# Hand-synchronised RWKV block and top-1 MoE layer with two post-layernorms, software-pipelined over 512-token chunks on five engines

A Trainium2 kernel in raw Bass, reviewed for correctness before it was run.

## The reference

~~~python
import numpy as np
import jax
import jax.numpy as jnp
def _softmax(x, axis=-1):
    return jax.nn.softmax(x, axis=axis)
def _gelu(x):
    return jax.nn.gelu(x, approximate=True)
def _silu(x):
    return jax.nn.silu(x)
def _sigmoid(x):
    return jax.nn.sigmoid(x)
def _layernorm(x, axis=-1, eps=1e-05):
    m = jnp.mean(x, axis=axis, keepdims=True)
    v = jnp.var(x, axis=axis, keepdims=True)
    return (x - m) / jnp.sqrt(v + eps)
def _scatter_add(tgt, idx, src, axis=0):
    return tgt.at[idx].add(src)
def _segment_sum(src, seg, n):
    return jax.ops.segment_sum(src, seg, n)
kernel_name = 'mk_seq_postln_d1_jaxref_r8_4c72c0'
def setup_inputs(seed: int=0):
    np.random.seed(seed)
    _w = jnp.asarray
    def _L0_attn_setup():
        import jax, jax.numpy as jnp
        import numpy as np
        LN_EPS = 1e-05
        NEG_INF = -1e+38
        def _layer_norm(x, g, b):
            mu = x.mean(-1, keepdims=True)
            var = ((x - mu) ** 2).mean(-1, keepdims=True)
            return (x - mu) * jax.lax.rsqrt(var + LN_EPS) * g + b
        def _wkv(w, u, k, v):
            B, T, C = k.shape
            kt = jnp.swapaxes(k, 0, 1)
            vt = jnp.swapaxes(v, 0, 1)
            aa0 = jnp.zeros((B, C), k.dtype)
            bb0 = jnp.zeros((B, C), k.dtype)
            pp0 = jnp.full((B, C), NEG_INF, k.dtype)
            def step(carry, inp):
                aa, bb, pp = carry
                kk, vv = inp
                p = jnp.maximum(pp, u + kk)
                e1 = jnp.exp(pp - p)
                e2 = jnp.exp(u + kk - p)
                y = (e1 * aa + e2 * vv) / (e1 + e2)
                p2 = jnp.maximum(pp + w, w + kk)
                e1u = jnp.exp(pp + w - p2)
                e2u = jnp.exp(w + kk - p2)
                aa2 = e1u * aa + e2u * vv
                bb2 = e1u + e2u
                pp2 = p2 + jnp.log(bb2)
                return ((aa2, bb2, pp2), y)
            _, ys = jax.lax.scan(step, (aa0, bb0, pp0), (kt, vt))
            return jnp.swapaxes(ys, 0, 1)
        def _shift(h):
            return jnp.pad(h[:, :-1, :], ((0, 0), (1, 0), (0, 0)))
        key = jax.random.key(seed)
        B, T, C = (8, 256, 128)
        ks = jax.random.split(key, 12)
        s = 0.02
        return {'x': jax.random.normal(ks[0], (B, T, C), jnp.float32), 'time_decay': jax.random.normal(ks[1], (C,), jnp.float32) * 0.01, 'time_first': jax.random.normal(ks[2], (C,), jnp.float32) * 0.01, 'w_tk': jax.random.normal(ks[3], (C, C), jnp.float32) * s, 'w_tv': jax.random.normal(ks[4], (C, C), jnp.float32) * s, 'w_tr': jax.random.normal(ks[5], (C, C), jnp.float32) * s, 'w_ck': jax.random.normal(ks[6], (C, 4 * C), jnp.float32) * s, 'w_cv': jax.random.normal(ks[7], (4 * C, C), jnp.float32) * s, 'w_cr': jax.random.normal(ks[8], (C, C), jnp.float32) * s, 'ln1_g': jnp.ones((C,), jnp.float32), 'ln1_b': jnp.zeros((C,), jnp.float32), 'ln2_g': jnp.ones((C,), jnp.float32), 'ln2_b': jnp.zeros((C,), jnp.float32), 'mix_k': jnp.ones((1, 1, C), jnp.float32), 'mix_v': jnp.ones((1, 1, C), jnp.float32), 'mix_r': jnp.ones((1, 1, C), jnp.float32), 'cmix_k': jnp.ones((1, 1, C), jnp.float32), 'cmix_r': jnp.ones((1, 1, C), jnp.float32)}
    _L0_attn_in = _L0_attn_setup()
    def _L0_ffn_setup():
        import jax, jax.numpy as jnp
        import numpy as np
        key = jax.random.key(seed)
        ks = jax.random.split(key, 4)
        B, T, M, E, F = (4, 256, 128, 8, 512)
        hidden_states = jax.random.normal(ks[0], (B, T, M), dtype=jnp.float32)
        wg = jax.random.normal(ks[1], (M, E), dtype=jnp.float32) * (1.0 / np.sqrt(M))
        w1 = jax.random.normal(ks[2], (E, M, F), dtype=jnp.float32) * (1.0 / np.sqrt(M))
        b1 = jnp.zeros((E, F), dtype=jnp.float32)
        w2 = jax.random.normal(ks[3], (E, F, M), dtype=jnp.float32) * (1.0 / np.sqrt(F))
        b2 = jnp.zeros((E, M), dtype=jnp.float32)
        return {'hidden_states': hidden_states, 'wg': wg, 'w1': w1, 'b1': b1, 'w2': w2, 'b2': b2}
    _L0_ffn_in = _L0_ffn_setup()
    _d = {'L0_attn_x': _L0_attn_in['x'], 'L0_attn_time_decay': _L0_attn_in['time_decay'], 'L0_attn_time_first': _L0_attn_in['time_first'], 'L0_attn_w_tk': _L0_attn_in['w_tk'], 'L0_attn_w_tv': _L0_attn_in['w_tv'], 'L0_attn_w_tr': _L0_attn_in['w_tr'], 'L0_attn_w_ck': _L0_attn_in['w_ck'], 'L0_attn_w_cv': _L0_attn_in['w_cv'], 'L0_attn_w_cr': _L0_attn_in['w_cr'], 'L0_attn_ln1_g': _L0_attn_in['ln1_g'], 'L0_attn_ln1_b': _L0_attn_in['ln1_b'], 'L0_attn_ln2_g': _L0_attn_in['ln2_g'], 'L0_attn_ln2_b': _L0_attn_in['ln2_b'], 'L0_attn_mix_k': _L0_attn_in['mix_k'], 'L0_attn_mix_v': _L0_attn_in['mix_v'], 'L0_attn_mix_r': _L0_attn_in['mix_r'], 'L0_attn_cmix_k': _L0_attn_in['cmix_k'], 'L0_attn_cmix_r': _L0_attn_in['cmix_r'], 'L0_ffn_wg': _L0_ffn_in['wg'], 'L0_ffn_w1': _L0_ffn_in['w1'], 'L0_ffn_b1': _L0_ffn_in['b1'], 'L0_ffn_w2': _L0_ffn_in['w2'], 'L0_ffn_b2': _L0_ffn_in['b2']}
    _x0 = _d['L0_attn_x']
    _d['L0_attn_x'] = jax.random.normal(jax.random.fold_in(jax.random.key(seed), 1), (2, 2048, 128), dtype=_x0.dtype)
    del _x0
    return _d
def reference(L0_attn_x, L0_attn_time_decay, L0_attn_time_first, L0_attn_w_tk, L0_attn_w_tv, L0_attn_w_tr, L0_attn_w_ck, L0_attn_w_cv, L0_attn_w_cr, L0_attn_ln1_g, L0_attn_ln1_b, L0_attn_ln2_g, L0_attn_ln2_b, L0_attn_mix_k, L0_attn_mix_v, L0_attn_mix_r, L0_attn_cmix_k, L0_attn_cmix_r, L0_ffn_wg, L0_ffn_w1, L0_ffn_b1, L0_ffn_w2, L0_ffn_b2):
    def _L0_attn_ref(x, time_decay, time_first, w_tk, w_tv, w_tr, w_ck, w_cv, w_cr, ln1_g, ln1_b, ln2_g, ln2_b, mix_k, mix_v, mix_r, cmix_k, cmix_r):
        import jax, jax.numpy as jnp
        import numpy as np
        LN_EPS = 1e-05
        NEG_INF = -1e+38
        def _layer_norm(x, g, b):
            mu = x.mean(-1, keepdims=True)
            var = ((x - mu) ** 2).mean(-1, keepdims=True)
            return (x - mu) * jax.lax.rsqrt(var + LN_EPS) * g + b
        def _wkv(w, u, k, v):
            B, T, C = k.shape
            kt = jnp.swapaxes(k, 0, 1)
            vt = jnp.swapaxes(v, 0, 1)
            aa0 = jnp.zeros((B, C), k.dtype)
            bb0 = jnp.zeros((B, C), k.dtype)
            pp0 = jnp.full((B, C), NEG_INF, k.dtype)
            def step(carry, inp):
                aa, bb, pp = carry
                kk, vv = inp
                p = jnp.maximum(pp, u + kk)
                e1 = jnp.exp(pp - p)
                e2 = jnp.exp(u + kk - p)
                y = (e1 * aa + e2 * vv) / (e1 + e2)
                p2 = jnp.maximum(pp + w, w + kk)
                e1u = jnp.exp(pp + w - p2)
                e2u = jnp.exp(w + kk - p2)
                aa2 = e1u * aa + e2u * vv
                bb2 = e1u + e2u
                pp2 = p2 + jnp.log(bb2)
                return ((aa2, bb2, pp2), y)
            _, ys = jax.lax.scan(step, (aa0, bb0, pp0), (kt, vt))
            return jnp.swapaxes(ys, 0, 1)
        def _shift(h):
            return jnp.pad(h[:, :-1, :], ((0, 0), (1, 0), (0, 0)))
        h = _layer_norm(x, ln1_g, ln1_b)
        hp = _shift(h)
        xk = h * mix_k + hp * (1.0 - mix_k)
        xv = h * mix_v + hp * (1.0 - mix_v)
        xr = h * mix_r + hp * (1.0 - mix_r)
        k = xk @ w_tk
        v = xv @ w_tv
        r = jax.nn.sigmoid(xr @ w_tr)
        y = _wkv(time_decay, time_first, k, v)
        x = x + r * y
        h2 = _layer_norm(x, ln2_g, ln2_b)
        hp2 = _shift(h2)
        ck = h2 * cmix_k + hp2 * (1.0 - cmix_k)
        cr = h2 * cmix_r + hp2 * (1.0 - cmix_r)
        kk = jnp.square(jax.nn.relu(ck @ w_ck))
        x = x + jax.nn.sigmoid(cr @ w_cr) * (kk @ w_cv)
        return x
    def _L0_ffn_ref(hidden_states, wg, w1, b1, w2, b2):
        import jax, jax.numpy as jnp
        import numpy as np
        B, T, M = hidden_states.shape
        E = wg.shape[1]
        S = B * T
        MIN_CAPACITY = 4
        C = max((S + E - 1) // E, MIN_CAPACITY)
        x = hidden_states.reshape(S, M)
        logits = x @ wg
        gates = jax.nn.softmax(logits, axis=-1)
        idx = jnp.argmax(gates, axis=-1)
        mask1 = jax.nn.one_hot(idx, E, dtype=gates.dtype)
        l_aux = jnp.sum(gates.mean(0) * mask1.mean(0)) * E
        locations1 = jnp.cumsum(mask1, axis=0) - 1.0
        mask1 = mask1 * (locations1 < C)
        gates1_s = jnp.sum(gates * mask1, axis=1)
        loc_s = jnp.sum(locations1 * mask1, axis=1).astype(jnp.int32)
        loc_sc = jax.nn.one_hot(loc_s, C, dtype=gates.dtype)
        combine_weights = jnp.einsum('se,sc->sec', gates1_s[:, None] * mask1, loc_sc)
        dispatch_mask = (combine_weights > 0).astype(x.dtype)
        dispatched = jnp.einsum('sec,sm->ecm', dispatch_mask, x)
        h = jax.nn.gelu(jnp.einsum('ecm,emf->ecf', dispatched, w1) + b1[:, None, :])
        expert_out = jnp.einsum('ecf,efm->ecm', h, w2) + b2[:, None, :]
        out = jnp.einsum('sec,ecm->sm', combine_weights, expert_out)
        return out.reshape(B, T, M)
    x = L0_attn_x
    x = _layernorm(x + _L0_attn_ref(x, L0_attn_time_decay, L0_attn_time_first, L0_attn_w_tk, L0_attn_w_tv, L0_attn_w_tr, L0_attn_w_ck, L0_attn_w_cv, L0_attn_w_cr, L0_attn_ln1_g, L0_attn_ln1_b, L0_attn_ln2_g, L0_attn_ln2_b, L0_attn_mix_k, L0_attn_mix_v, L0_attn_mix_r, L0_attn_cmix_k, L0_attn_cmix_r), axis=-1)
    x = _layernorm(x + _L0_ffn_ref(x, L0_ffn_wg, L0_ffn_w1, L0_ffn_b1, L0_ffn_w2, L0_ffn_b2), axis=-1)
    return x
_drawn_inputs = setup_inputs
def setup_inputs(seed=0):
    import zlib
    import numpy as np
    out = dict(_drawn_inputs(seed))
    spreads = {'L0_attn_ln1_g': (1.0, 0.2),
     'L0_attn_ln1_b': (0.0, 0.1),
     'L0_attn_ln2_g': (1.0, 0.6),
     'L0_attn_ln2_b': (0.0, 0.586),
     'L0_attn_mix_k': (1.0, 0.6),
     'L0_attn_mix_v': (1.0, 0.588),
     'L0_attn_mix_r': (1.0, 0.6),
     'L0_attn_cmix_k': (1.0, 0.6),
     'L0_attn_cmix_r': (1.0, 0.6),
     'L0_ffn_b1': (0.0, 0.334),
     'L0_ffn_b2': (0.0, 0.1)}
    factors = {'L0_attn_time_first': 200.0, 'L0_attn_w_ck': 2.828, 'L0_attn_w_cr': 6.385}
    for name, (base, spread) in spreads.items():
        noise = np.random.default_rng([zlib.crc32(name.encode()), seed]).standard_normal(out[name].shape)
        drawn = base * np.exp(spread * noise) if base else spread * noise
        out[name] = jnp.asarray(drawn.astype(out[name].dtype))
    for name, factor in factors.items():
        out[name] = (out[name] * factor).astype(out[name].dtype)
    return out
~~~

## The kernel

A first version; none has passed the check yet.

The kernel runs the whole layer in raw Bass. An RWKV time-mix and channel-mix feed a layernorm, a capacity-limited top-1 MoE with scatter dispatch, and a final layernorm. The recurrence becomes three hardware scans per chunk: a running max, a rescaled sum and the value accumulator. Each sigmoid is written as a tanh. Eight chunks pass through nine stages, each with a fixed lag from `STAGES`, so every engine works on several chunks at once. All ordering is by explicit semaphores, and eight PSUM banks are time-shared.

~~~python
from contextlib import ExitStack
import concourse.bass as bass
from concourse import mybir
ALU = mybir.AluOpType
ACT = mybir.ActivationFunctionType
AX = mybir.AxisListType
F32 = mybir.dt.float32
BF16 = mybir.dt.bfloat16
U32 = mybir.dt.uint32
P = 128
LN_EPS = 1e-05
NEG_INF = -1e38
BIG = 3e38
W_, U_, G1, B1, G2, B2, MK, MV, MR, CK, CR = range(11)
NVEC = 11
def rwkv_moe_kernel(nc, x, time_decay, time_first, w_tk, w_tv, w_tr, w_ck, w_cv, w_cr,
                    ln1_g, ln1_b, ln2_g, ln2_b, mix_k, mix_v, mix_r, cmix_k, cmix_r,
                    wg, w1, b1, w2, b2, out):
    B, T, C = x.shape
    E, _, F = w1.shape
    N = B * T
    TILE = P
    CH = 512
    TPC = CH // TILE
    NCH = N // CH
    CPB = T // CH
    FB = F // P
    CAP = (N + E - 1) // E
    SPE = CAP // TILE
    ROW = C + 2
    GATE, TOK = C, C + 1
    TRASH = E * CAP
    assert C == P and CAP == CH and F == 4 * P
    xf = x.rearrange("b (k j p) c -> (b k) p j c", p=TILE, j=TPC)
    of = out.rearrange("b (k j p) c -> (b k) p j c", p=TILE, j=TPC)
    out_rows = out.rearrange("b t c -> (b t) c")
    disp = nc.dram_tensor("disp", [TRASH + N, ROW], F32, kind="Internal").ap()
    disp_t = disp[0:TRASH, :].rearrange("(e j p) r -> e p j r", p=TILE, j=SPE)
    with ExitStack() as ctx:
        def sb(name, shape, dt=F32):
            return ctx.enter_context(nc.sbuf_tensor(name, shape, dt))
        def sem(name):
            return ctx.enter_context(nc.semaphore(name))
        def bank(name):
            return ctx.enter_context(nc.psum_tensor(name, [P, 512], F32))
        ps_k, ps_vr, ps_ta, ps_tb = bank("ps_k"), bank("ps_vr"), bank("ps_ta"), bank("ps_tb")
        ps_h = [bank("ps_h0"), bank("ps_h1")]
        ps_cv, ps_cr = bank("ps_cv"), bank("ps_cr")
        x_sb = sb("x_sb", [P, NCH, TPC, C])
        vrows = sb("vrows", [NVEC + E * FB, P])
        vcol = sb("vcol", [P, NVEC + E * FB])
        wt_sb = sb("wt_sb", [P, 4, C])
        wm_sb = sb("wm_sb", [P, 4, 2, C])
        wck_sb = sb("wck_sb", [P, F])
        wcv_sb = sb("wcv_sb", [P, FB, C])
        wg_sb = sb("wg_sb", [P, E])
        w1_sb = sb("w1_sb", [P, E, F])
        w2_sb = sb("w2_sb", [P, E, FB, C])
        b2_sb = sb("b2_sb", [P, E, C])
        ident = sb("ident", [P, P])
        tri = sb("tri", [P, P], BF16)
        ones = sb("ones", [P, P], BF16)
        mhalf = sb("mhalf", [P, TPC])
        iota_e = sb("iota_e", [P, TPC, E])
        iota_e8 = sb("iota_e8", [P, TPC, E])
        tokf = sb("tokf", [P, NCH, TPC])
        omix = sb("omix", [P, 5])
        nuh = sb("nuh", [P, 1])
        fill = sb("fill", [P, SPE, ROW])
        hT = sb("hT", [P, B, T + 1])
        h2T = sb("h2T", [P, B, T + 1])
        def two(name, shape, dt=F32):
            return [sb(f"{name}{i}", shape, dt) for i in range(2)]
        mv1, mv2, mv3 = two("mv1", [P, TPC, 2]), two("mv2", [P, TPC, 2]), two("mv3", [P, TPC, 2])
        st = two("st", [P, TPC, 6])
        lnw = sb("lnw", [P, 3, 2, 4, TPC])
        xn = two("xn", [P, TPC, C])
        Mx = two("Mx", [P, CH + 1])
        Sx = two("Sx", [P, CH + 1])
        Ax = two("Ax", [P, CH + 1])
        G = two("G", [P, CH])
        EF = two("EF", [P, 2, CH])
        LS = two("LS", [P, CH])
        AB = two("AB", [P, 2, CH])
        V = two("V", [P, CH])
        TH = two("TH", [P, CH])
        THR = two("THR", [P, CH])
        Y = two("Y", [P, CH])
        x1 = two("x1", [P, TPC, C])
        x2n = two("x2n", [P, TPC, C])
        cx = two("cx", [P, CH])
        rl = two("rl", [P, CH])
        kk = two("kk", [P, FB, CH])
        thc = two("thc", [P, TPC, C])
        z = two("z", [P, TPC, C])
        rows = two("rows", [P, TPC, ROW])
        drp = two("drp", [P, TPC, C])
        dsc = sb("dsc", [P, 3, TPC])
        x3T = sb("x3T", [P, CH])
        mx = sb("mx", [P, TPC])
        lg = sb("lg", [P, TPC, E])
        ex = sb("ex", [P, TPC, E])
        sm = sb("sm", [P, TPC])
        cand = sb("cand", [P, TPC, E])
        eidx = sb("eidx", [P, TPC])
        oh = sb("oh", [P, TPC, E], BF16)
        ohs = sb("ohs", [P, 2, E], BF16)
        ohr = sb("ohr", [P, E])
        loc8 = sb("loc8", [P, TPC, E])
        loc = sb("loc", [P, TPC])
        keep = sb("keep", [P, TPC])
        slot = sb("slot", [P, TPC])
        sidx = two("sidx", [P, TPC], U32)
        er, eT = rows, V
        tid = two("tid", [P, SPE], U32)
        S = {}
        def s(name):
            if name not in S:
                S[name] = sem(name)
            return S[name]
        names = """w_in v_in vt vcol cst id0 fillset disp_fill out_drop wmix mset hzero
            ln1_st ln1_mv ln_pool xn xnT hT kmm vmm rmm m0 mscan gdone efin efexp s0 sscan lns
            delta abin abexp th v_sb thr bv a0 ascan df q y ry ryT x1 ln2_st ln2_mv x2n x2nT h2T
            cx ck hmm relu kk crmm thc cvmm p2 zz ln3_st ln3_mv xx x3 drop x3T_mm x3T lgmm
            r0 r1 rexp rsum rgate rcand ridx oh rankmm ohs rloc8 rloc rkeep rslot rsub rsc sidx
            e_T e_x e_h e_g e_y e_yb e_z e_st e_mv e_norm e_tid""".split()
        for n_ in names:
            s(n_)
        x_in = [sem(f"x_in{c}") for c in range(NCH)]
        e_in = [sem(f"e_in{i}") for i in range(2)]
        scat = [sem(f"scat{i}") for i in range(2)]
        osc = [sem(f"osc{i}") for i in range(2)]
        dout = [sem(f"dout{i}") for i in range(2)]
        STAGES = [("sscan", 2), ("ln1", 0), ("delta", 2), ("kk", 5), ("mscan", 1), ("y", 3),
                  ("out", 6), ("x1", 4), ("route", 6)]
        STEPS = NCH + max(l for _, l in STAGES)
        def run(fns):
            for i in range(STEPS):
                for n_, lag in STAGES:
                    if n_ in fns and 0 <= i - lag < NCH:
                        fns[n_](i - lag)
        def cols(c):
            b, k = divmod(c, CPB)
            return b, k * CH + 1
        block = ctx.enter_context(nc.Block())
        @block.sync
        def _(sp):
            for r, v_ in enumerate((time_decay, time_first, ln1_g, ln1_b, ln2_g, ln2_b)):
                sp.dma_start(vrows[r:r + 1, :], v_.rearrange("(a c) -> a c", a=1)).then_inc(s("v_in"), 16)
            for r, v_ in enumerate((mix_k, mix_v, mix_r, cmix_k, cmix_r)):
                sp.dma_start(vrows[6 + r:7 + r, :], v_.rearrange("a b c -> (a b) c")).then_inc(s("v_in"), 16)
            sp.dma_start(vrows[NVEC:, :], b1.rearrange("e (j p) -> (e j) p", p=P)).then_inc(s("v_in"), 16)
            sp.dma_start(x_sb[:, 0], xf[0]).then_inc(x_in[0], 16)
            for r, w_ in enumerate((w_tk, w_tv, w_tr, w_cr)):
                sp.dma_start(wt_sb[:, r, :], w_).then_inc(s("w_in"), 16)
            sp.dma_start(x_sb[:, 1], xf[1]).then_inc(x_in[1], 16)
            sp.dma_start(wck_sb[:, :], w_ck).then_inc(s("w_in"), 16)
            sp.dma_start(wcv_sb[:, :, :], w_cv.rearrange("(f p) c -> p f c", p=P)).then_inc(s("w_in"), 16)
            sp.dma_start(wg_sb[:, :], wg).then_inc(s("w_in"), 16)
            sp.wait_ge(s("fillset"), 2)
            for e in range(E):
                sp.dma_start(disp_t[e], fill[:, :, :]).then_inc(s("disp_fill"), 16)
            for c in range(2, NCH):
                sp.dma_start(x_sb[:, c], xf[c]).then_inc(x_in[c], 16)
            sp.dma_start(w1_sb[:, :, :], w1.rearrange("e c f -> c e f")).then_inc(s("w_in"), 16)
            for e in range(E):
                sp.dma_start(w2_sb[:, e, :, :], w2[e].rearrange("(f p) c -> p f c", p=P)).then_inc(s("w_in"), 16)
            sp.dma_start(b2_sb[:, :, :], b2.partition_broadcast(P)).then_inc(s("w_in"), 16)
            for c in range(NCH):
                sp.wait_ge(s("drop"), c + 1)
                sp.dma_start(of[c], drp[c % 2][:, :, :]).then_inc(dout[c % 2], 16)
            for e in range(E):
                if e == 0:
                    sp.wait_ge(scat[0], 16 * TPC * NCH // 2)
                    sp.wait_ge(scat[1], 16 * TPC * NCH // 2)
                if e >= 2:
                    sp.wait_ge(s("e_z"), e - 1)
                    sp.wait_ge(s("e_tid"), e - 1)
                sp.dma_start(er[e % 2][:, :, :], disp_t[e]).then_inc(e_in[e % 2], 16)
            sp.wait_ge(dout[0], 16 * NCH // 2)
            sp.wait_ge(dout[1], 16 * NCH // 2)
        W_ATT = 16 * 7
        W_ALL = W_ATT + 16 * (1 + E + 1)
        @block.gpsimd
        def _(pool):
            g = nc.gpsimd
            g.memset(fill[:, :, :], 0.0).then_inc(s("fillset"), 1)
            pool.wait_ge(s("fillset"), 1)
            g.memset(fill[:, :, TOK:TOK + 1], float(4 * N)).then_inc(s("fillset"), 1)
            g.memset(ident[:, :], 0.0).then_inc(s("id0"), 1)
            g.memset(tri[:, :], 1.0).then_inc(s("id0"), 1)
            g.memset(ones[:, :], 1.0).then_inc(s("cst"), 1)
            g.memset(mhalf[:, :], -0.5).then_inc(s("cst"), 1)
            pool.wait_ge(s("id0"), 2)
            g.affine_select(out=ident[:, :], in_=ident[:, :], compare_op=ALU.not_equal, fill=1.0, base=0,
                            pattern=[[-1, P]], channel_multiplier=1).then_inc(s("cst"), 1)
            g.affine_select(out=tri[:, :], in_=tri[:, :], compare_op=ALU.is_gt, fill=0.0, base=0,
                            pattern=[[1, P]], channel_multiplier=-1).then_inc(s("cst"), 1)
            g.iota(iota_e[:, :, :], pattern=[[0, TPC], [1, E]], base=0, channel_multiplier=0,
                   allow_small_or_imprecise_dtypes=True).then_inc(s("cst"), 1)
            g.iota(iota_e8[:, :, :], pattern=[[0, TPC], [1, E]], base=E, channel_multiplier=0,
                   allow_small_or_imprecise_dtypes=True).then_inc(s("cst"), 1)
            g.iota(tokf[:, :, :], pattern=[[CH, NCH], [TILE, TPC]], base=0, channel_multiplier=1,
                   allow_small_or_imprecise_dtypes=True).then_inc(s("cst"), 1)
            step = [0]
            def link(ins):
                step[0] += 1
                ins.then_inc(s("ln_pool"), 1)
                pool.wait_ge(s("ln_pool"), step[0])
            def norm(k, p, mv, src, dst, done):
                w = lnw[:, k, p]
                link(g.tensor_scalar(w[:, 0, :], mv[:, :, 1], 1.0, LN_EPS, ALU.mult, ALU.add))
                link(g.tensor_tensor(w[:, 1, :], w[:, 0, :], mhalf[:, :], ALU.pow))
                link(g.tensor_tensor(w[:, 2, :], mv[:, :, 0], w[:, 1, :], ALU.mult))
                link(g.tensor_scalar(w[:, 3, :], w[:, 2, :], -1.0, 0.0, ALU.mult, ALU.add))
                for j in range(TPC):
                    last = g.tensor_scalar(dst(j), src(j), w[:, 1, j:j + 1], w[:, 3, j:j + 1], ALU.mult, ALU.add)
                last.then_inc(done, 1)
            def ln1(c):
                p = c % 2
                pool.wait_ge(s("ln1_mv"), c + 1)
                if c >= 2:
                    pool.wait_ge(s("xnT"), c - 1)
                norm(0, p, mv1[p], lambda j: x_sb[:, c, j, :], lambda j: xn[p][:, j, :], s("xn"))
            def x1s(c):
                p = c % 2
                pool.wait_ge(s("ln2_mv"), c + 1)
                if c >= 2:
                    pool.wait_ge(s("x2nT"), c - 1)
                norm(1, p, mv2[p], lambda j: x1[p][:, j, :], lambda j: x2n[p][:, j, :], s("x2n"))
                pool.wait_ge(s("xn"), c + 1)
                g.tensor_tensor(x_sb[:, c], x_sb[:, c], x1[p][:, :, :], ALU.add).then_inc(s("xx"), 1)
            def outs(c):
                p = c % 2
                pool.wait_ge(s("ln3_mv"), c + 1)
                if c >= 2:
                    pool.wait_ge(scat[p], 16 * TPC * (c // 2))
                    pool.wait_ge(s("x3T_mm"), c - 1)
                norm(2, p, mv3[p], lambda j: z[p][:, j, :], lambda j: rows[p][:, j, 0:C], s("x3"))
                w = lnw[:, 2, p]
                link(g.tensor_tensor(dsc[:, 0, :], w[:, 1, :], w[:, 1, :], ALU.mult))
                link(g.tensor_tensor(dsc[:, 1, :], dsc[:, 0, :], mv3[p][:, :, 1], ALU.mult))
                link(g.tensor_scalar(dsc[:, 0, :], dsc[:, 1, :], 1.0, LN_EPS, ALU.mult, ALU.add))
                link(g.tensor_tensor(dsc[:, 1, :], dsc[:, 0, :], mhalf[:, :], ALU.pow))
                if c >= 2:
                    pool.wait_ge(dout[p], 16 * (c // 2))
                pool.wait_ge(s("x3"), c + 1)
                for j in range(TPC):
                    last = g.tensor_scalar(drp[p][:, j, :], rows[p][:, j, 0:C], dsc[:, 1, j:j + 1], 0.0,
                                           ALU.mult, ALU.add)
                last.then_inc(s("drop"), 1)
            def route(c):
                p = c % 2
                if c == 0:
                    pool.wait_ge(s("disp_fill"), 16 * E)
                pool.wait_ge(s("rgate"), 2 * c + 2)
                pool.wait_ge(s("sidx"), c + 1)
                for j in range(TPC):
                    g.indirect_dma_start(out=disp[:, :], out_offset=bass.IndirectOffsetOnAxis(ap=sidx[p][:, j:j + 1], axis=0),
                                         in_=rows[p][:, j, :], in_offset=None).then_inc(scat[p], 16)
            run({"ln1": ln1, "x1": x1s, "out": outs, "route": route})
            def send(e):
                p = e % 2
                pool.wait_ge(s("e_norm"), e + 1)
                pool.wait_ge(s("e_tid"), e + 1)
                if e == 0:
                    pool.wait_ge(dout[0], 16 * NCH // 2)
                    pool.wait_ge(dout[1], 16 * NCH // 2)
                for j in range(SPE):
                    g.indirect_dma_start(out=out_rows, out_offset=bass.IndirectOffsetOnAxis(ap=tid[p][:, j:j + 1], axis=0),
                                         in_=xn[p][:, j, :], in_offset=None, bounds_check=N - 1,
                                         oob_is_err=False).then_inc(osc[p], 16)
            for e in range(E):
                p = e % 2
                pool.wait_ge(s("e_mv"), e + 1)
                if e >= 2:
                    pool.wait_ge(osc[p], 16 * SPE * (e // 2))
                norm(0, p, mv1[p], lambda j: z[p][:, j, :], lambda j: xn[p][:, j, :], s("e_norm"))
                send(e)
            pool.wait_ge(osc[0], 16 * SPE * E // 2)
            pool.wait_ge(osc[1], 16 * SPE * E // 2)
        @block.scalar
        def _(act):
            a = nc.scalar
            def ln1(c):
                b, t = cols(c)
                act.wait_ge(s("xnT"), c + 1)
                if c == 0:
                    act.wait_ge(s("vcol"), 1)
                a.activation(hT[:, b, t:t + CH], ps_ta[:, :], ACT.Identity, scale=vcol[:, G1:G1 + 1],
                             bias=vcol[:, B1:B1 + 1]).then_inc(s("hT"), 1)
            def mscan(c):
                p = c % 2
                act.wait_ge(s("efin"), c + 1)
                a.activation(EF[p][:, 0, :], EF[p][:, 0, :], ACT.Exp)
                a.activation(EF[p][:, 1, :], EF[p][:, 1, :], ACT.Exp, scale=-1.0).then_inc(s("efexp"), 1)
            def sscan(c):
                p = c % 2
                act.wait_ge(s("sscan"), c + 1)
                a.activation(LS[p][:, :], Sx[p][:, 0:CH], ACT.Ln).then_inc(s("lns"), 1)
            def delta(c):
                p = c % 2
                act.wait_ge(s("vmm"), c + 1)
                if c >= 2:
                    act.wait_ge(s("y"), c - 1)
                a.activation(V[p][:, :], ps_vr[:, :], ACT.Copy).then_inc(s("v_sb"), 1)
                act.wait_ge(s("abin"), c + 1)
                a.activation(AB[p][:, 0, :], AB[p][:, 0, :], ACT.Exp)
                a.activation(AB[p][:, 1, :], AB[p][:, 1, :], ACT.Exp, scale=-1.0).then_inc(s("abexp"), 1)
                a.activation(TH[p][:, :], LS[p][:, :], ACT.Tanh, scale=0.5, bias=nuh[:, 0:1]).then_inc(s("th"), 1)
                act.wait_ge(s("rmm"), c + 1)
                if c >= 2:
                    act.wait_ge(s("ry"), c - 1)
                a.activation(THR[p][:, :], ps_vr[:, :], ACT.Tanh, scale=0.5).then_inc(s("thr"), 1)
            def x1s(c):
                p = c % 2
                b, t = cols(c)
                act.wait_ge(s("x2nT"), c + 1)
                if c == 0:
                    act.wait_ge(s("hzero"), 2)
                a.activation(h2T[:, b, t:t + CH], ps_ta[:, :], ACT.Identity, scale=vcol[:, G2:G2 + 1],
                             bias=vcol[:, B2:B2 + 1]).then_inc(s("h2T"), 1)
                act.wait_ge(s("h2T"), c + 1)
                if c >= 2:
                    act.wait_ge(s("hmm"), FB * (c - 1))
                a.activation(cx[p][:, :], h2T[:, b, t - 1:t - 1 + CH], ACT.Copy,
                             scale=omix[:, 3:4]).then_inc(s("cx"), 1)
            def kks(c):
                for f in range(FB):
                    n = FB * c + f
                    act.wait_ge(s("hmm"), n + 1)
                    if n >= 2:
                        act.wait_ge(s("kk"), n - 1)
                    a.activation(rl[n % 2][:, :], ps_h[n % 2][:, :], ACT.Relu).then_inc(s("relu"), 1)
                act.wait_ge(s("crmm"), c + 1)
                if c >= 2:
                    act.wait_ge(s("p2"), c - 1)
                a.activation(thc[c % 2][:, :, :].rearrange("p j c -> p (j c)"), ps_cr[:, :], ACT.Tanh,
                             scale=0.5).then_inc(s("thc"), 1)
            def outs(c):
                act.wait_ge(s("x3T_mm"), c + 1)
                if c >= 1:
                    act.wait_ge(s("lgmm"), c)
                a.activation(x3T[:, :], ps_tb[:, :], ACT.Copy).then_inc(s("x3T"), 1)
            def route(c):
                act.wait_ge(s("r1"), c + 1)
                a.activation(ex[:, :, :], lg[:, :, :], ACT.Exp).then_inc(s("rexp"), 1)
            run({"sscan": sscan, "ln1": ln1, "delta": delta, "kk": kks, "mscan": mscan, "out": outs,
                 "x1": x1s, "route": route})
            for e in range(E):
                p = e % 2
                act.wait_ge(s("e_T"), e + 1)
                if e >= 2:
                    act.wait_ge(s("e_h"), FB * (e - 1))
                a.activation(eT[p][:, :], [ps_ta, ps_tb][p][:, :], ACT.Copy).then_inc(s("e_x"), 1)
                if e >= 2:
                    act.wait_ge(s("e_y"), e - 1)
                for f in range(FB):
                    act.wait_ge(s("e_h"), FB * e + f + 1)
                    a.activation(kk[p][:, f, :], ps_h[f % 2][:, :], ACT.Gelu_apprx_tanh,
                                 bias=vcol[:, NVEC + e * FB + f:NVEC + e * FB + f + 1]).then_inc(s("e_g"), 1)
        @block.vector
        def _(dve):
            v = nc.vector
            for b in range(B):
                v.memset(hT[:, b, 0:1], 0.0).then_inc(s("mset"), 1)
            for b in range(B):
                v.memset(h2T[:, b, 0:1], 0.0).then_inc(s("hzero"), 1)
            v.memset(ohs[:, 0, :], 0.0).then_inc(s("ohs"), 1)
            dve.wait_ge(s("vt"), 1)
            v.tensor_copy(vcol[:, :], ps_k[:, 0:NVEC + E * FB]).then_inc(s("vcol"), 1)
            dve.wait_ge(s("vcol"), 1)
            v.tensor_scalar(omix[:, :], vcol[:, MK:MK + 5], -1.0, 1.0, ALU.mult, ALU.add).then_inc(s("wmix"), 1)
            v.tensor_scalar(nuh[:, :], vcol[:, U_:U_ + 1], -0.5, None, ALU.mult).then_inc(s("wmix"), 1)
            dve.wait_ge(s("wmix"), 2)
            dve.wait_ge(s("w_in"), W_ATT)
            for r, m in enumerate((0, 1, 2, 4)):
                v.tensor_scalar(wm_sb[:, r, 0, :], wt_sb[:, r, :], vcol[:, MK + m:MK + m + 1], None, ALU.mult)\
                    .then_inc(s("wmix"), 1)
                v.tensor_scalar(wm_sb[:, r, 1, :], wt_sb[:, r, :], omix[:, m:m + 1], None, ALU.mult)\
                    .then_inc(s("wmix"), 1)
            def stats(c, src, mv, s_st, s_mv):
                for j in range(TPC):
                    last = v.bn_stats(st[c % 2][:, j, :], src(j))
                last.then_inc(s_st, 1)
                dve.wait_ge(s_st, c + 1)
                for j in range(TPC):
                    last = v.bn_aggr(mv[:, j, :], st[c % 2][:, j, :])
                last.then_inc(s_mv, 1)
            def ln1(c):
                dve.wait_ge(x_in[c], 16)
                if c >= 2:
                    dve.wait_ge(s("xn"), c - 1)
                stats(c, lambda j: x_sb[:, c, j, :], mv1[c % 2], s("ln1_st"), s("ln1_mv"))
            def carry(c, buf, init, done):
                if c % CPB == 0:
                    v.memset(buf[c % 2][:, 0:1], init).then_inc(done, 1)
                else:
                    v.tensor_copy(buf[c % 2][:, 0:1], buf[1 - c % 2][:, CH:CH + 1]).then_inc(done, 1)
                dve.wait_ge(done, c + 1)
            def mscan(c):
                p = c % 2
                carry(c, Mx, NEG_INF, s("m0"))
                dve.wait_ge(s("kmm"), c + 1)
                v.tensor_tensor_scan(Mx[p][:, 1:CH + 1], vcol[:, W_:W_ + 1].broadcast_to([P, CH]), ps_k[:, :],
                                     Mx[p][:, 0:1], ALU.add, ALU.max).then_inc(s("mscan"), 1)
                dve.wait_ge(s("mscan"), c + 1)
                v.scalar_tensor_tensor(G[p][:, :], Mx[p][:, 0:CH], vcol[:, W_:W_ + 1], ps_k[:, :],
                                       ALU.add, ALU.subtract).then_inc(s("gdone"), 1)
                dve.wait_ge(s("gdone"), c + 1)
                v.tensor_scalar(EF[p][:, 0, :], G[p][:, :], 0.0, None, ALU.min)
                v.tensor_scalar(EF[p][:, 1, :], G[p][:, :], 0.0, None, ALU.max).then_inc(s("efin"), 1)
            def sscan(c):
                p = c % 2
                carry(c, Sx, 1.0, s("s0"))
                dve.wait_ge(s("efexp"), c + 1)
                v.tensor_tensor_scan(Sx[p][:, 1:CH + 1], EF[p][:, 0, :], EF[p][:, 1, :], Sx[p][:, 0:1],
                                     ALU.mult, ALU.add).then_inc(s("sscan"), 1)
            def delta(c):
                p = c % 2
                dve.wait_ge(s("lns"), c + 1)
                v.tensor_tensor(LS[p][:, :], LS[p][:, :], G[p][:, :], ALU.add).then_inc(s("delta"), 1)
                dve.wait_ge(s("delta"), c + 1)
                v.tensor_scalar(AB[p][:, 0, :], LS[p][:, :], 0.0, None, ALU.min)
                v.tensor_scalar(AB[p][:, 1, :], LS[p][:, :], 0.0, None, ALU.max).then_inc(s("abin"), 1)
            def ys(c):
                p = c % 2
                carry(c, Ax, 0.0, s("a0"))
                dve.wait_ge(s("abexp"), c + 1)
                dve.wait_ge(s("v_sb"), c + 1)
                v.tensor_tensor(AB[p][:, 1, :], AB[p][:, 1, :], V[p][:, :], ALU.mult).then_inc(s("bv"), 1)
                dve.wait_ge(s("bv"), c + 1)
                v.tensor_tensor_scan(Ax[p][:, 1:CH + 1], AB[p][:, 0, :], AB[p][:, 1, :], Ax[p][:, 0:1],
                                     ALU.mult, ALU.add).then_inc(s("ascan"), 1)
                dve.wait_ge(s("ascan"), c + 1)
                if c >= 2:
                    dve.wait_ge(s("ryT"), c - 1)
                v.tensor_tensor(Y[p][:, :], Ax[p][:, 0:CH], V[p][:, :], ALU.subtract).then_inc(s("df"), 1)
                dve.wait_ge(s("df"), c + 1)
                dve.wait_ge(s("th"), c + 1)
                v.scalar_tensor_tensor(Y[p][:, :], TH[p][:, :], 1.0, Y[p][:, :], ALU.add, ALU.mult)\
                    .then_inc(s("q"), 1)
                dve.wait_ge(s("q"), c + 1)
                v.scalar_tensor_tensor(Y[p][:, :], Y[p][:, :], 0.5, V[p][:, :], ALU.mult, ALU.add)\
                    .then_inc(s("y"), 1)
                dve.wait_ge(s("y"), c + 1)
                dve.wait_ge(s("thr"), c + 1)
                v.scalar_tensor_tensor(Y[p][:, :], THR[p][:, :], 1.0, Y[p][:, :], ALU.add, ALU.mult)\
                    .then_inc(s("ry"), 1)
            def x1s(c):
                p = c % 2
                b, t = cols(c)
                dve.wait_ge(s("ryT"), c + 1)
                if c >= 2:
                    dve.wait_ge(s("xx"), c - 1)
                v.scalar_tensor_tensor(x1[p][:, :, :].rearrange("p j c -> p (j c)"), ps_tb[:, :], 0.5,
                                       x_sb[:, c].rearrange("p j c -> p (j c)"), ALU.mult, ALU.add)\
                    .then_inc(s("x1"), 1)
                dve.wait_ge(s("x1"), c + 1)
                if c >= 2:
                    dve.wait_ge(s("x2n"), c - 1)
                stats(c, lambda j: x1[p][:, j, :], mv2[p], s("ln2_st"), s("ln2_mv"))
            def kks(c):
                p = c % 2
                b, t = cols(c)
                dve.wait_ge(s("cx"), c + 1)
                v.scalar_tensor_tensor(cx[p][:, :], h2T[:, b, t:t + CH], vcol[:, CK:CK + 1], cx[p][:, :],
                                       ALU.mult, ALU.add).then_inc(s("ck"), 1)
                if c >= 2:
                    dve.wait_ge(s("cvmm"), c - 1)
                for f in range(FB):
                    n = FB * c + f
                    dve.wait_ge(s("relu"), n + 1)
                    v.tensor_tensor(kk[p][:, f, :], ps_h[n % 2][:, :], rl[n % 2][:, :], ALU.mult)\
                        .then_inc(s("kk"), 1)
            def outs(c):
                p = c % 2
                dve.wait_ge(s("cvmm"), c + 1)
                dve.wait_ge(s("thc"), c + 1)
                if c >= 2:
                    dve.wait_ge(s("x3"), c - 1)
                zf = z[p][:, :, :].rearrange("p j c -> p (j c)")
                v.scalar_tensor_tensor(zf, thc[p][:, :, :].rearrange("p j c -> p (j c)"), 1.0, ps_cv[:, :],
                                       ALU.add, ALU.mult).then_inc(s("p2"), 1)
                dve.wait_ge(s("p2"), c + 1)
                dve.wait_ge(s("xx"), c + 1)
                v.scalar_tensor_tensor(zf, zf, 0.5, x_sb[:, c].rearrange("p j c -> p (j c)"),
                                       ALU.mult, ALU.add).then_inc(s("zz"), 1)
                dve.wait_ge(s("zz"), c + 1)
                if c >= 2:
                    dve.wait_ge(s("drop"), c - 1)
                stats(c, lambda j: z[p][:, j, :], mv3[p], s("ln3_st"), s("ln3_mv"))
            def route(c):
                p = c % 2
                lps = ps_cr[:, 0:TPC * E].rearrange("p (j e) -> p j e", e=E)
                rps = ps_cr[:, TPC * E:2 * TPC * E].rearrange("p (j e) -> p j e", e=E)
                def wide(t):
                    return t.unsqueeze(2).broadcast_to([P, TPC, E])
                dve.wait_ge(s("lgmm"), c + 1)
                v.tensor_reduce(mx[:, :], lps, AX.X, ALU.max).then_inc(s("r0"), 1)
                dve.wait_ge(s("r0"), c + 1)
                v.tensor_tensor(lg[:, :, :], lps, wide(mx[:, :]), ALU.subtract).then_inc(s("r1"), 1)
                dve.wait_ge(s("r1"), c + 1)
                v.tensor_scalar(cand[:, :, :], lg[:, :, :], 0.0, -float(E), ALU.is_equal, ALU.mult)\
                    .then_inc(s("rcand"), 1)
                dve.wait_ge(s("rcand"), 2 * c + 1)
                v.tensor_tensor(cand[:, :, :], cand[:, :, :], iota_e8[:, :, :], ALU.add).then_inc(s("rcand"), 1)
                dve.wait_ge(s("rcand"), 2 * c + 2)
                v.tensor_reduce(eidx[:, :], cand[:, :, :], AX.X, ALU.min).then_inc(s("ridx"), 1)
                dve.wait_ge(s("ridx"), c + 1)
                v.tensor_tensor(oh[:, :, :], iota_e[:, :, :], wide(eidx[:, :]), ALU.is_equal).then_inc(s("oh"), 1)
                dve.wait_ge(s("rexp"), c + 1)
                v.tensor_reduce(sm[:, :], ex[:, :, :], AX.X, ALU.add).then_inc(s("rsum"), 1)
                dve.wait_ge(s("rsum"), c + 1)
                dve.wait_ge(s("x3"), c + 1)
                v.reciprocal(rows[p][:, :, GATE], sm[:, :]).then_inc(s("rgate"), 1)
                v.tensor_copy(rows[p][:, :, TOK], tokf[:, c, :]).then_inc(s("rgate"), 1)
                dve.wait_ge(s("oh"), c + 1)
                v.tensor_reduce(ohr[:, :], oh[:, :, :].rearrange("p j e -> p e j"), AX.X, ALU.add)\
                    .then_inc(s("rloc8"), 1)
                dve.wait_ge(s("rloc8"), 2 * c + 1)
                v.tensor_tensor(ohs[:, 1 - p, :], ohs[:, p, :], ohr[:, :], ALU.add).then_inc(s("ohs"), 1)
                dve.wait_ge(s("rankmm"), c + 1)
                v.tensor_tensor(loc8[:, :, :], rps, oh[:, :, :], ALU.mult).then_inc(s("rloc8"), 1)
                dve.wait_ge(s("rloc8"), 2 * c + 2)
                v.tensor_reduce(loc[:, :], loc8[:, :, :], AX.X, ALU.add).then_inc(s("rloc"), 1)
                dve.wait_ge(s("rloc"), c + 1)
                v.tensor_scalar(keep[:, :], loc[:, :], float(CAP), None, ALU.is_lt).then_inc(s("rkeep"), 1)
                v.scalar_tensor_tensor(slot[:, :], eidx[:, :], float(CAP), loc[:, :], ALU.mult, ALU.add)\
                    .then_inc(s("rslot"), 1)
                dve.wait_ge(s("rslot"), c + 1)
                v.scalar_tensor_tensor(slot[:, :], slot[:, :], -float(TRASH), tokf[:, c, :], ALU.add, ALU.subtract)\
                    .then_inc(s("rsub"), 1)
                dve.wait_ge(s("rsub"), c + 1)
                v.tensor_tensor(slot[:, :], slot[:, :], keep[:, :], ALU.mult).then_inc(s("rsc"), 1)
                dve.wait_ge(s("rsc"), c + 1)
                if c >= 2:
                    dve.wait_ge(scat[p], 16 * TPC * (c // 2))
                v.scalar_tensor_tensor(sidx[p][:, :], slot[:, :], float(TRASH), tokf[:, c, :], ALU.add, ALU.add)\
                    .then_inc(s("sidx"), 1)
            run({"sscan": sscan, "ln1": ln1, "delta": delta, "kk": kks, "mscan": mscan, "y": ys,
                 "out": outs, "x1": x1s, "route": route})
            for e in range(E):
                p = e % 2
                dve.wait_ge(e_in[p], 16 * (e // 2 + 1))
                if e >= 2:
                    dve.wait_ge(osc[p], 16 * SPE * (e // 2))
                v.tensor_copy(tid[p][:, :], er[p][:, :, TOK]).then_inc(s("e_tid"), 1)
                if e == 0:
                    dve.wait_ge(s("w_in"), W_ALL)
                dve.wait_ge(s("e_y"), e + 1)
                dve.wait_ge(s("drop") if e < 2 else s("e_norm"), NCH if e < 2 else e - 1)
                yb = [ps_cv, ps_cr][p][:, :].rearrange("p (j c) -> p j c", c=C)
                v.tensor_tensor(z[p][:, :, :], yb, b2_sb[:, e:e + 1, :].broadcast_to([P, SPE, C]), ALU.add)\
                    .then_inc(s("e_yb"), 1)
                dve.wait_ge(s("e_yb"), e + 1)
                for j in range(SPE):
                    last = v.scalar_tensor_tensor(z[p][:, j, :], z[p][:, j, :], er[p][:, j, GATE:GATE + 1],
                                                  er[p][:, j, 0:C], ALU.mult, ALU.add)
                last.then_inc(s("e_z"), 1)
                dve.wait_ge(s("e_z"), e + 1)
                stats(e, lambda j: z[p][:, j, :], mv1[p], s("e_st"), s("e_mv"))
        @block.tensor
        def _(pe):
            t_ = nc.tensor
            NV = NVEC + E * FB
            pe.wait_ge(s("cst"), 7)
            pe.wait_ge(s("v_in"), 16 * 12)
            t_.transpose(ps_k[:, 0:NV], vrows[:, :], ident[0:NV, 0:NV]).then_inc(s("vt"), 1)
            pe.wait_ge(s("wmix"), 10)
            pe.wait_ge(s("mset"), B)
            def turn(dst, src, done):
                for j in range(TPC):
                    last = t_.transpose(dst[:, j * TILE:(j + 1) * TILE], src(j), ident[:, :])
                last.then_inc(done, 1)
            def mixed(dst, r, b, t, done):
                t_.matmul(dst[:, :], wm_sb[:, r, 0, :], hT[:, b, t:t + CH], start=True, stop=False)
                t_.matmul(dst[:, :], wm_sb[:, r, 1, :], hT[:, b, t - 1:t - 1 + CH], start=False, stop=True)\
                    .then_inc(done, 1)
            def ln1(c):
                pe.wait_ge(s("xn"), c + 1)
                if c >= 1:
                    pe.wait_ge(s("hT"), c)
                if c >= 5:
                    pe.wait_ge(s("h2T"), c - 4)
                turn(ps_ta, lambda j: xn[c % 2][:, j, :], s("xnT"))
            def mscan(c):
                b, t = cols(c)
                pe.wait_ge(s("hT"), c + 1)
                if c >= 1:
                    pe.wait_ge(s("gdone"), c)
                mixed(ps_k, 0, b, t, s("kmm"))
            def delta(c):
                b, t = cols(c)
                if c >= 1:
                    pe.wait_ge(s("thr"), c)
                mixed(ps_vr, 1, b, t, s("vmm"))
                pe.wait_ge(s("v_sb"), c + 1)
                mixed(ps_vr, 2, b, t, s("rmm"))
            def ys(c):
                pe.wait_ge(s("ry"), c + 1)
                if c >= 1:
                    pe.wait_ge(s("x1"), c)
                if c >= 4:
                    pe.wait_ge(s("x3T"), c - 3)
                turn(ps_tb, lambda j: Y[c % 2][:, j * TILE:(j + 1) * TILE], s("ryT"))
            def x1s(c):
                pe.wait_ge(s("x2n"), c + 1)
                pe.wait_ge(s("hT"), min(c + 5, NCH))
                turn(ps_ta, lambda j: x2n[c % 2][:, j, :], s("x2nT"))
            def kks(c):
                p = c % 2
                b, t = cols(c)
                pe.wait_ge(s("ck"), c + 1)
                for f in range(FB):
                    n = FB * c + f
                    if n >= 2:
                        pe.wait_ge(s("kk"), n - 1)
                    t_.matmul(ps_h[n % 2][:, :], wck_sb[:, f * P:(f + 1) * P], cx[p][:, :], start=True, stop=True)\
                        .then_inc(s("hmm"), 1)
                if c >= 1:
                    pe.wait_ge(s("rloc8"), 2 * c)
                for j in range(TPC):
                    o = ps_cr[:, j * C:(j + 1) * C]
                    a_ = t + j * TILE
                    t_.matmul(o, h2T[:, b, a_:a_ + TILE], wm_sb[:, 3, 0, :], start=True, stop=False)
                    last = t_.matmul(o, h2T[:, b, a_ - 1:a_ - 1 + TILE], wm_sb[:, 3, 1, :], start=False, stop=True)
                last.then_inc(s("crmm"), 1)
                pe.wait_ge(s("kk"), FB * (c + 1))
                if c >= 1:
                    pe.wait_ge(s("p2"), c)
                for j in range(TPC):
                    for f in range(FB):
                        last = t_.matmul(ps_cv[:, j * C:(j + 1) * C], kk[p][:, f, j * TILE:(j + 1) * TILE],
                                         wcv_sb[:, f, :], start=(f == 0), stop=(f == FB - 1))
                last.then_inc(s("cvmm"), 1)
            def outs(c):
                pe.wait_ge(s("x3"), c + 1)
                pe.wait_ge(s("x1"), min(c + 3, NCH))
                turn(ps_tb, lambda j: rows[c % 2][:, j, 0:C], s("x3T_mm"))
                pe.wait_ge(s("x3T"), c + 1)
                pe.wait_ge(s("thc"), c + 1)
                for j in range(TPC):
                    last = t_.matmul(ps_cr[:, j * E:(j + 1) * E], x3T[:, j * TILE:(j + 1) * TILE], wg_sb[:, :],
                                     start=True, stop=True)
                last.then_inc(s("lgmm"), 1)
            def route(c):
                R = TPC * E
                pe.wait_ge(s("oh"), c + 1)
                pe.wait_ge(s("ohs"), c + 1)
                ohf = oh[:, :, :].rearrange("p j e -> p (j e)")
                t_.matmul(ps_cr[:, R:2 * R], tri[:, :], ohf, start=True, stop=False)
                t_.matmul(ps_cr[:, R:2 * R].rearrange("p (j e) -> p j e", e=E), ones[:, :],
                          ohs[:, c % 2:c % 2 + 1, :].broadcast_to([P, TPC, E]), start=False, stop=False)
                for i in range(TPC - 1):
                    last = t_.matmul(ps_cr[:, R + (i + 1) * E:2 * R].rearrange("p (j e) -> p j e", e=E), ones[:, :],
                                     oh[:, i:i + 1, :].broadcast_to([P, TPC - 1 - i, E]),
                                     start=False, stop=(i == TPC - 2))
                last.then_inc(s("rankmm"), 1)
            run({"ln1": ln1, "delta": delta, "kk": kks, "mscan": mscan, "y": ys, "out": outs,
                 "x1": x1s, "route": route})
            pe.wait_ge(s("w_in"), W_ALL)
            def second(e):
                p = e % 2
                pe.wait_ge(s("e_g"), FB * (e + 1))
                if e >= 2:
                    pe.wait_ge(s("e_yb"), e - 1)
                if e == 1:
                    pe.wait_ge(s("rloc8"), 2 * NCH)
                for j in range(SPE):
                    for f in range(FB):
                        last = t_.matmul([ps_cv, ps_cr][p][:, j * C:(j + 1) * C], kk[p][:, f, j * TILE:(j + 1) * TILE],
                                         w2_sb[:, e, f, :], start=(f == 0), stop=(f == FB - 1))
                last.then_inc(s("e_y"), 1)
            for e in range(E):
                p = e % 2
                pe.wait_ge(e_in[p], 16 * (e // 2 + 1))
                if e >= 2:
                    pe.wait_ge(s("e_x"), e - 1)
                turn([ps_ta, ps_tb][p], lambda j: er[p][:, j, 0:C], s("e_T"))
                pe.wait_ge(s("e_x"), e + 1)
                for f in range(FB):
                    n = FB * e + f
                    if n >= 2:
                        pe.wait_ge(s("e_g"), n - 1)
                    t_.matmul(ps_h[f % 2][:, :], w1_sb[:, e, f * P:(f + 1) * P], eT[p][:, :], start=True, stop=True)\
                        .then_inc(s("e_h"), 1)
                if e >= 1:
                    second(e - 1)
            second(E - 1)
_INS = ['L0_attn_x', 'L0_attn_time_decay', 'L0_attn_time_first', 'L0_attn_w_tk', 'L0_attn_w_tv', 'L0_attn_w_tr',
        'L0_attn_w_ck', 'L0_attn_w_cv', 'L0_attn_w_cr', 'L0_attn_ln1_g', 'L0_attn_ln1_b', 'L0_attn_ln2_g',
        'L0_attn_ln2_b', 'L0_attn_mix_k', 'L0_attn_mix_v', 'L0_attn_mix_r', 'L0_attn_cmix_k', 'L0_attn_cmix_r',
        'L0_ffn_wg', 'L0_ffn_w1', 'L0_ffn_b1', 'L0_ffn_w2', 'L0_ffn_b2']
_OUTS = [((2, 2048, 128), 'float32')]
def kernel(**inputs):
    import numpy as _np
    import concourse.bacc as _bacc
    from concourse import mybir as _mybir
    from concourse.bass_utils import run_bass_kernel_spmd as _run
    nc = _bacc.Bacc("TRN2", target_bir_lowering=False, num_devices=1)
    arrays, args = {}, []
    for name in _INS:
        a = _np.ascontiguousarray(inputs[name])
        arrays[f"in_{name}_dram"] = a
        args.append(nc.dram_tensor(f"in_{name}_dram", a.shape, _mybir.dt.from_np(a.dtype), kind="ExternalInput").ap())
    for i, (shape, dtype) in enumerate(_OUTS):
        dt = _mybir.dt.from_np(_np.dtype(dtype))
        args.append(nc.dram_tensor(f"out_{i}_dram", shape, dt, kind="ExternalOutput").ap())
    rwkv_moe_kernel(nc, *args)
    r = _run(nc, [arrays], core_ids=[0])
    return r.results[0]["out_0_dram"]
~~~

## The check

The check is the build for the chip, then a run in the instruction-level simulator with its race detector on. The run must end, and the outputs must be finite and agree with the reference within bounds. The ways it can end:

A. it passes
B. a data race: two accesses to the same memory (SBUF, PSUM or DRAM) that nothing orders, a PSUM bank conflict among them
C. a semaphore race: a wait that different increments can meet, or an increment or clear that is not ordered with a wait and can change what the wait sees
D. deadlock or hang: instructions wait on each other for ever, whether the build finds the cycle, the simulator stops, or the run times out
E. NaN or inf turns up in an output or on the way
F. wrong values: finite, but they differ from the reference by more than the check allows
G. a read of memory that was never written or still holds another tile's data, or an access out of bounds
H. the build refuses the kernel: no space, an operand or instruction that the hardware rules do not allow, or a check of the builder such as low-precision accumulation
I. the chip stops the program with an error

## The review, before the run

**Pipeline order against the waits (highest risk).** `run` calls, in each step i, the stages in list order with chunk i − lag. At step 6 the TensorE stream is ln1(6), delta(4), kk(1), mscan(5), y(3), out(0), x1(2), route(0).

`ps_cr` is shared by the gate matmuls of `kks`, the logits of `outs` and the ranks of `route`. TensorE `kks` guards it with `if c >= 1: pe.wait_ge(s("rloc8"), 2 * c)`. For c = 1 that needs `rloc8` ≥ 2.

- `rloc8` is incremented only in VectorE `route`, twice per chunk, so the value 2 needs all of route(0) up to `loc8`.
- VectorE route(0) opens with `dve.wait_ge(s("lgmm"), c + 1)`. `lgmm` comes from TensorE out(0), and the second `rloc8` also needs `rankmm` from TensorE route(0).
- kk has lag 5; out and route have lag 6. kk(1), out(0) and route(0) therefore all fall in step 6, and kk stands ahead of the other two in the list.

TensorE therefore waits in kk(1) for work queued behind it in its own stream. The other engines then stop:
- ScalarE in kk(1) waits for `crmm` ≥ 2.
- VectorE finishes kk(1), then mscan(5) waits for `kmm` ≥ 6, also behind kk(1) on TensorE.
- GpSimd out(0) waits for `ln3_mv`; Sync waits for `drop` ≥ 1.

No other increment can free the cycle. Steps 0 to 5 close: kk(0) has no such wait, and y(1) waits for `x1` ≥ 1, which VectorE reaches in step 4.

**`ps_tb`, a second fault behind the first.** In step 6 TensorE y(3) writes `ps_tb`, then out(0) writes it again. The guard `pe.wait_ge(s("x1"), min(c + 3, NCH))` asks only for x1(2). VectorE reads y(3) in x1(3), one step later, and would get transposed x3. Asking for c + 4 would form another cycle, since x1(3) follows route(0) on VectorE.

**`ps_ta`.** ln1(c) waits for `hT` ≥ c and `h2T` ≥ c − 4; x1(c) waits for `hT` ≥ c + 5. Once ln1 runs out, kk(c − 1), earlier in the same step, covers it. Safe.

**DMA semaphores.** `scat`, `dout`, `e_in` and `osc` alternate by parity, and each wait equals everything issued so far. `v_in` (192) and `disp_fill` (128) wait for all. `w_in` is the exception: `dve.wait_ge(s("w_in"), W_ATT)` asks for 112 of 272, and Sync may already have issued the `w1` load on the same semaphore. The Trainium skill, "DMA: Bandwidth & Descriptors", says DMA completions are not FIFO per issuing engine, so other loads can fill that count. If the detector reports this at once, it precedes the hang.

**Other buffers.** `V`, `TH` and `THR` are held by `y` and `ry`. `rows` is held by `scat`, `x3T_mm` and `drop`. `kk` is held by `cvmm`, then `e_y`. `sidx` and `tid` are held by `scat` and `osc`. All counts match. Same-engine chains wait on their own increments.

**Space.** SBUF sums to about 210,760 bytes per partition against about 212,800 usable: tight, but it fits with small padding. PSUM uses exactly eight banks. About 111 semaphores are used.

**Numerics.** pp = w + M + ln S reproduces the reference recurrence. The −1e38 start gives exp 0 and tanh −1, both finite. The strict `tri`, the bf16 counts (at most 32) and the slot arithmetic are exact. Unfilled slots carry token 16384 and fall outside `bounds_check`.

**Builder risk.** `ALU.pow` in a GpSimd `tensor_tensor`, `Copy` with a pointer scale and the uint32 output look plausible, but no line here proves them.

Least trust: the `rloc8` wait in TensorE `kks`.

A 1%, B 4%, C 17%, D 67%, E 1%, F 2%, G 1%, H 6%, I 1%.
Forecast: D.

## The result

The version failed with a semaphore race.

~~~text
SemaphoreRace: SP (I-88) increments semaphore 100:w_in from 112 to 128 and is not ordered after DVE (I-1391)'s wait for it >= 112, which can be met by SP (I-65) (incremented it to 16), SP (I-66) (incremented it to 32), SP (I-67) (incremented it to 48), SP (I-68) (incremented it to 64), SP (I-70) (incremented it to 80), SP (I-71) (incremented it to 96), SP (I-72) (incremented it to 112) and also by SP (I-66) (incremented it to 32), SP (I-67) (incremented it to 48), SP (I-68) (incremented it to 64), SP (I-70) (incremented it to 80), SP (I-71) (incremented it to 96), SP (I-72) (incremented it to 112) and this update: on hardware the wait may pass after either.
~~~

## The repair

A later version passed the same check. Against the failing version:

~~~diff
--- before.py
+++ after.py
@@ -118,7 +118,7 @@
             if name not in S:
                 S[name] = sem(name)
             return S[name]
-        names = """w_in v_in vt vcol cst id0 fillset disp_fill out_drop wmix mset hzero
+        names = """w_in we_in v_in vt vcol cst id0 fillset disp_fill out_drop wmix mset hzero
             ln1_st ln1_mv ln_pool xn xnT hT kmm vmm rmm m0 mscan gdone efin efexp s0 sscan lns
             delta abin abexp th v_sb thr bv a0 ascan df q y ry ryT x1 ln2_st ln2_mv x2n x2nT h2T
             cx ck hmm relu kk crmm thc cvmm p2 zz ln3_st ln3_mv xx x3 drop x3T_mm x3T lgmm
@@ -131,8 +131,8 @@
         scat = [sem(f"scat{i}") for i in range(2)]
         osc = [sem(f"osc{i}") for i in range(2)]
         dout = [sem(f"dout{i}") for i in range(2)]
-        STAGES = [("sscan", 2), ("ln1", 0), ("delta", 2), ("kk", 5), ("mscan", 1), ("y", 3),
-                  ("out", 6), ("x1", 4), ("route", 6)]
+        STAGES = [("sscan", 2), ("y", 3), ("ln1", 0), ("x1", 3), ("kk", 4), ("delta", 2), ("out", 4),
+                  ("mscan", 1), ("route", 4)]
         STEPS = NCH + max(l for _, l in STAGES)
         def run(fns):
             for i in range(STEPS):
@@ -162,10 +162,10 @@
                 sp.dma_start(disp_t[e], fill[:, :, :]).then_inc(s("disp_fill"), 16)
             for c in range(2, NCH):
                 sp.dma_start(x_sb[:, c], xf[c]).then_inc(x_in[c], 16)
-            sp.dma_start(w1_sb[:, :, :], w1.rearrange("e c f -> c e f")).then_inc(s("w_in"), 16)
+            sp.dma_start(w1_sb[:, :, :], w1.rearrange("e c f -> c e f")).then_inc(s("we_in"), 16)
             for e in range(E):
-                sp.dma_start(w2_sb[:, e, :, :], w2[e].rearrange("(f p) c -> p f c", p=P)).then_inc(s("w_in"), 16)
-            sp.dma_start(b2_sb[:, :, :], b2.partition_broadcast(P)).then_inc(s("w_in"), 16)
+                sp.dma_start(w2_sb[:, e, :, :], w2[e].rearrange("(f p) c -> p f c", p=P)).then_inc(s("we_in"), 16)
+            sp.dma_start(b2_sb[:, :, :], b2.partition_broadcast(P)).then_inc(s("we_in"), 16)
             for c in range(NCH):
                 sp.wait_ge(s("drop"), c + 1)
                 sp.dma_start(of[c], drp[c % 2][:, :, :]).then_inc(dout[c % 2], 16)
@@ -180,7 +180,7 @@
             sp.wait_ge(dout[0], 16 * NCH // 2)
             sp.wait_ge(dout[1], 16 * NCH // 2)
         W_ATT = 16 * 7
-        W_ALL = W_ATT + 16 * (1 + E + 1)
+        W_EXP = 16 * (1 + E + 1)
         @block.gpsimd
         def _(pool):
             g = nc.gpsimd
@@ -547,7 +547,7 @@
                     dve.wait_ge(osc[p], 16 * SPE * (e // 2))
                 v.tensor_copy(tid[p][:, :], er[p][:, :, TOK]).then_inc(s("e_tid"), 1)
                 if e == 0:
-                    dve.wait_ge(s("w_in"), W_ALL)
+                    dve.wait_ge(s("we_in"), W_EXP)
                 dve.wait_ge(s("e_y"), e + 1)
                 dve.wait_ge(s("drop") if e < 2 else s("e_norm"), NCH if e < 2 else e - 1)
                 yb = [ps_cv, ps_cr][p][:, :].rearrange("p (j c) -> p j c", c=C)
@@ -581,8 +581,8 @@
                 pe.wait_ge(s("xn"), c + 1)
                 if c >= 1:
                     pe.wait_ge(s("hT"), c)
-                if c >= 5:
-                    pe.wait_ge(s("h2T"), c - 4)
+                if c >= 4:
+                    pe.wait_ge(s("h2T"), c - 3)
                 turn(ps_ta, lambda j: xn[c % 2][:, j, :], s("xnT"))
             def mscan(c):
                 b, t = cols(c)
@@ -601,12 +601,12 @@
                 pe.wait_ge(s("ry"), c + 1)
                 if c >= 1:
                     pe.wait_ge(s("x1"), c)
-                if c >= 4:
-                    pe.wait_ge(s("x3T"), c - 3)
+                if c >= 2:
+                    pe.wait_ge(s("x3T"), c - 1)
                 turn(ps_tb, lambda j: Y[c % 2][:, j * TILE:(j + 1) * TILE], s("ryT"))
             def x1s(c):
                 pe.wait_ge(s("x2n"), c + 1)
-                pe.wait_ge(s("hT"), min(c + 5, NCH))
+                pe.wait_ge(s("hT"), min(c + 4, NCH))
                 turn(ps_ta, lambda j: x2n[c % 2][:, j, :], s("x2nT"))
             def kks(c):
                 p = c % 2
@@ -636,7 +636,7 @@
                 last.then_inc(s("cvmm"), 1)
             def outs(c):
                 pe.wait_ge(s("x3"), c + 1)
-                pe.wait_ge(s("x1"), min(c + 3, NCH))
+                pe.wait_ge(s("x1"), min(c + 2, NCH))
                 turn(ps_tb, lambda j: rows[c % 2][:, j, 0:C], s("x3T_mm"))
                 pe.wait_ge(s("x3T"), c + 1)
                 pe.wait_ge(s("thc"), c + 1)
@@ -659,7 +659,7 @@
                 last.then_inc(s("rankmm"), 1)
             run({"ln1": ln1, "delta": delta, "kk": kks, "mscan": mscan, "y": ys, "out": outs,
                  "x1": x1s, "route": route})
-            pe.wait_ge(s("w_in"), W_ALL)
+            pe.wait_ge(s("we_in"), W_EXP)
             def second(e):
                 p = e % 2
                 pe.wait_ge(s("e_g"), FB * (e + 1))
~~~

## Which parts matter

Each of these was run through the same check:

- the repair without its part at lines 121 to 121 (from `names = """w_in v_in vt vcol cst id0 fillset disp_fill out_drop wmix m`) of the failing version: passed the check
- the repair without its part at lines 584 to 585 (from `if c >= 5:`) of the failing version: passed the check
- only the part of the repair at lines 134 to 168 (from `STAGES = [("sscan", 2), ("ln1", 0), ("delta", 2), ("kk", 5), ("mscan",`) of the failing version: deadlocked ("DeadlockException: Deadlock detected! / simulate(): machine quiescent with 34 timeline(s) still parked — deadlock: /   core 0 I-1509: parked on SemWait { wait: SyncWait { sync_type: semaphore, id: 118, ant_name: Some("kmm"), wait_mode: sem_ge_imm, wait_value: Some(3), wait_reg: None }, receive_overhead_ns: 7 }")
- the repair without its part at lines 604 to 609 (from `if c >= 4:`) of the failing version: deadlocked ("DeadlockException: Deadlock detected! / simulate(): machine quiescent with 34 timeline(s) still parked — deadlock: /   core 0 I-1509: parked on SemWait { wait: SyncWait { sync_type: semaphore, id: 119, ant_name: Some("kmm"), wait_mode: sem_ge_imm, wait_value: Some(3), wait_reg: None }, receive_overhead_ns: 7 }")
- only the part of the repair at lines 121 to 121 (from `names = """w_in v_in vt vcol cst id0 fillset disp_fill out_drop wmix m`) of the failing version: failed with a semaphore race, as before
- only the part of the repair at lines 584 to 585 (from `if c >= 5:`) of the failing version: failed with a semaphore race, as before

## Why

**The fault.** One semaphore counts two groups of loads, and a wait in the middle of the count stands for the first group only. Sync raises `w_in` by 16 for each of seven attention-side loads: four `wt_sb`, then `wck_sb`, `wcv_sb` and `wg_sb`. The same queue later raises it for `w1_sb`, eight `w2_sb` loads and `b2_sb`, so the total is 17 × 16 = 272. The Vector engine waits with `dve.wait_ge(s("w_in"), W_ATT)`, where `W_ATT = 16 * 7` = 112.

Counting from the message, I-65 to I-68 are the `wt_sb` loads, I-69 is `x_sb[:, 1]`, and I-70 to I-72 are `wck_sb`, `wcv_sb` and `wg_sb`. Next come the wait on `fillset` (I-73), eight fills (I-74 to I-81) and six x loads (I-82 to I-87). I-88 is the `w1_sb` load, which takes `w_in` "from 112 to 128".

Between I-72 and I-88 Sync waits only for `fillset`, which GpSimd raises. Nothing makes Sync wait for the Vector engine, so I-88 can be in flight while I-1391 still waits. The value 112 can then be made of the seven `w_in` loads among I-65 to I-72, or of six of them plus I-88, with I-65 (`w_tk`) still outstanding. The tool lists exactly these two sets.

**What removes it.** The expert loads move to their own semaphore, as in `then_inc(s("we_in"), 16)`. `w_in` then ends at 112, so `W_ATT` is its full total and can be reached only when all seven loads have landed. This is a cure, not a way round the check. The waits on `we_in` for `W_EXP` must follow, because the old `W_ALL` of 272 on `w_in` could no longer be reached.

**What the runs of parts show.** The part at lines 134 to 168 alone, which holds both `STAGES` and the Sync increments, gave no semaphore race but deadlocked. The `names` line is not needed: the repair passes without it, since `s()` creates a semaphore on first use. The `h2T` change is not needed either.

**The rest of the repair has nothing to do with the race.** `STAGES` and the waits on `hT`, `x3T` and `x1` concern the pipeline. The part at lines 604 to 609, which changes the waits on `x3T` and `hT`, is needed once x1 has lag 3; by the code it is the `hT` wait that deadlocks. In step 3 TensorE runs y(0), ln1(3), x1(0), delta(1), mscan(2). With the old wait, x1(0) asks for `hT` ≥ 5. The fifth `hT` comes from ScalarE ln1(4), which is fed by TensorE ln1(4) in step 4, later in TensorE's own stream. The Vector engine's mscan(2), also in step 3, is then left waiting for `kmm` ≥ 3, the wait printed in both deadlocks.

**Not settled.** No run shows the `we_in` split with the old `STAGES`. By the code that version would hang: in step 6 TensorE's kk(1) comes before out(0) and route(0), and waits for `rloc8` ≥ 2, which needs both. The new lags put route(0) one step before kk(1). The `x1` change in `outs` was not run separately.

## On a chip

It can do harm: the Trainium skill, "DMA: Bandwidth & Descriptors", says that a later DMA's early engine completions can fill a count shared with an earlier one, and reports stale data seen that way. Here the Vector engine could scale a `wt_sb` slice that is only partly loaded, and TensorE, ordered behind it through `wmix`, could read other weights too early. How often is not shown; fourteen other transfers are queued between the two groups, so one DMA engine would have to run well ahead of another.

## The review in hindsight

The review named the cause but chose another letter. It quoted `dve.wait_ge(s("w_in"), W_ATT)`, counted 112 of 272, saw that `w1` uses the same semaphore, and gave C 17%.

What went wrong is the weight given after "If the detector reports this at once, it precedes the hang." That condition was left open, though the code orders the two places. The wait stands in the Vector engine's preamble, before `run` starts, and the `w1` load is reached by Sync after one wait on `fillset` alone. The cycle through `rloc8` needs step 6 of the pipeline. Because a run may stop at the first fault it meets, the early fault should have outweighed the later one.

The cycle itself holds on the code, and the repair changed the lags concerned, but no run shows it in this version.

## What to carry to other kernels

When DMAs raise a shared semaphore, each wait should ask for the total of all increments that can have been issued by then. For a wait on a subtotal, check that no later DMA on that semaphore can start before the earlier group has landed; otherwise give each group its own semaphore. When several faults are found, place each in execution order, because an early one can hide the rest. After changing the lags of a software pipeline, recompute every wait whose constant encodes a distance between stages: here an old `hT` constant under new lags deadlocked.
